# A change to a kernel

A Trainium2 kernel in raw Bass. Each change is traced through the code before it is run; then its result is given, and at the end why.

## The inputs

From the reference program:

~~~python
kernel_name = 'mk_xattn_ffn_d4_seqx_r4_e49ff5'
~~~

The reference program's inputs, by name, type and shape:

~~~text
x: float32 [8, 256, 256]
ctx_2048: float32 [8, 256, 512]
mask_BxS2_if0: int32 [8, 256]
mask_BxS2_fk1: float32 [8, 256]
L0_xattn_W_in: float32 [256, 256]
L0_xattn_b_in: float32 [256]
L0_xattn_g_res: float32 [256]
L0_xattn_g_init: float32 [512]
L0_ffn_g_info: float32 [12, 2, 256]
L0_ffn_W_qkv: float32 [256, 768]
L0_ffn_W_proj: float32 [256, 256]
L0_ffn_b_proj: float32 [256]
L1_xattn_w_qkv: float32 [768, 256]
L1_xattn_w_proj: float32 [256, 256]
L1_xattn_b_proj: float32 [256]
L1_ffn_router_w: float32 [8, 256]
L1_ffn_w1: float32 [256, 3072]
L1_ffn_w2: float32 [3072, 256]
L2_xattn_Wq: float32 [256, 1024]
L2_xattn_Wkv: float32 [512, 2048]
L2_xattn_null_kv: float32 [2, 64]
L2_xattn_Wout: float32 [1024, 256]
L2_xattn_ln_scale: float32 [256]
L2_xattn_ln_bias: float32 [256]
L2_ffn_k0: bool [512, 1024]
L2_ffn_k1: bool [1024, 1024]
L2_ffn_k2: bool [1024, 256]
L2_ffn_s0: float32 []
L2_ffn_s1: float32 []
L2_ffn_s2: float32 []
L3_xattn_W_src: float32 [512, 512]
L3_xattn_b_src: float32 [512]
L3_xattn_W_tgt: float32 [256, 256]
L3_xattn_b_tgt: float32 [256]
L3_xattn_W_out: float32 [256, 512]
L3_xattn_b_out: float32 [256]
L3_ffn_in_proj_w: float32 [768, 256]
L3_ffn_in_proj_b: float32 [768]
L3_ffn_out_proj_w: float32 [256, 256]
L3_ffn_out_proj_b: float32 [256]
L3_ffn_ln1_g: float32 [256]
L3_ffn_ln1_b: float32 [256]
L3_ffn_ln2_g: float32 [256]
L3_ffn_ln2_b: float32 [256]
L3_ffn_wg: float32 [256, 8]
L3_ffn_w1: float32 [8, 256, 1024]
L3_ffn_b1: float32 [8, 1024]
L3_ffn_w2: float32 [8, 1024, 256]
L3_ffn_b2: float32 [8, 256]
~~~

## The kernel

This version passes the check below. Parts that the changes do not touch are left out, as marked.

~~~python
from contextlib import ExitStack
import math
import numpy as np
import concourse.bass as bass
from concourse import mybir
STAGES = 8
F32 = mybir.dt.float32
BF16 = mybir.dt.bfloat16
I32 = mybir.dt.int32
U32 = mybir.dt.uint32
U8 = mybir.dt.uint8
ALU = mybir.AluOpType
# ... lines 13 to 15 left out
B, N, D = 8, 256, 256
T = B * N
P = 128
KD = D // P
# ... lines 20 to 22 left out
KC = DC // P
# ... lines 24 to 60 left out
def build(nc, A, out):
    top = ExitStack()
    with top:
        g = Program()
        g.nc, g.A = nc, A
        def sb(name, shape, dt=F32, ctx=top):
            return ctx.enter_context(nc.sbuf_tensor(name, shape, dt))
# ... lines 68 to 76 left out
        g.sb, g.sem = sb, sem
        g.bank = [top.enter_context(nc.psum_tensor(f"bank{i}", [P, 512], F32)) for i in range(8)]
        g.X = sb("X", [P, KD, T])
        g.XN = sb("XN", [P, KD, T])
# ... lines 81 to 147 left out
def layer_norm_phase(g, tag, src=None, dst=None, gain=None, shift=None, resid=None, rms_gain=None, eps=None,
# ... lines 149 to 155 left out
    S = Program()
    (S.mean_ready, S.centred, S.squared, S.var_ready, S.std_ready, S.rstd_ready, S.spread, S.normed) = (
        g.sem(f"{tag}_{n}") for n in names)
# ... lines 159 to 161 left out
    with nc.Block() as block:
# ... lines 163 to 208 left out
        def _(v):
            with v.Fori(0, NG // 2) as pair:
# ... lines 211 to 233 left out
                for j in range(2):
                    v.wait_ge(S.spread, gi + j + 1)
                    for k in range(KD):
# ... lines 237 to 248 left out
                        else:
                            done = v.scalar_tensor_tensor(g.ln_sq[:, j, k], g.ln_cent[:, j, k], gain[:, k:k + 1],
# ... lines 251 to 260 left out
def depool_layer(g):
    nc, A = g.nc, g.A
    ident, iota, chan = g.c("ident"), g.c("iota"), g.c("chan")
    with ExitStack() as ctx:
        sb = lambda n, s, dt=F32: g.sb("dp_" + n, s, dt, ctx)
        W = sb("W", [P, KD, D])
        bias = sb("bias", [P, KD])
# ... lines 268 to 341 left out
        with nc.Block() as block:
# ... lines 343 to 395 left out
            def _(pe):
                with pe.Fori(0, NG) as gi:
                    pe.wait_ge(us, 5 * gi + 5)
                    for m in range(KD):
# ... lines 400 to 402 left out
                        for bb in range(2):
                            for c in range(2):
                                mm = pe.matmul(g.bank[m][:, bb * N:(bb + 1) * N], u[:, 2 * bb + c, m * P:(m + 1) * P],
                                               gd[:, c, bb * N:(bb + 1) * N], start=False,
# ... lines 407 to 419 stand in the diff
    FILLS = NB
    HF = 256 // dh
    RF = HF // (2 * per)
    FB = heads // HF
    OC = heads * dh // P
# ... lines 425 to 431 stand in the diff
    spreadS = sb("spread", [P, 2, 512])
    outT = sb("outT", [P, OC, N])
    (scored, maxed, exped, turned, copied_v, copied_a, ready, freed_v, freed_a, valued, inverted, widened, scaled) = (
        g.sem(f"{tag}_{n}") for n in ("scored", "maxed", "exped", "turned", "copied_by_vector", "copied_by_scalar",
                                      "shared_ready", "freed_by_vector", "freed_by_scalar", "valued", "inverted",
                                      "widened", "scaled"))
    ld = [g.sem(f"{tag}_loaded{j}") for j in range(2)] if n_loads else None
    S = [g.bank[u] for u in range(4)]
# ... lines 440 to 449 left out
    if reg is not None:
# ... lines 451 to 457 left out
        rout = sb("rout", [P, KD, REG])
# ... lines 459 to 481 stand in the diff
            return front[use[2]][0]
# ... lines 483 to 485 left out
    ready_at, freed_at, counts = {}, {}, {"v": 0, "a": 0}
    for n, use in enumerate(order):
        ready_at[use] = n + 1
        counts[freer(use)] += 1
        freed_at[use] = counts[freer(use)]
    def wait_freed(eng, use):
        eng.wait_ge(freed_v if freer(use) == "v" else freed_a, freed_at[use])
    def wait_front(eng, b):
        for who in "va":
            last = [("front", b, k) for k in range(len(front)) if front[k][0] == who]
            if last:
                wait_freed(eng, last[-1])
    def shared_bank(use):
        n = ready_at[use] - 1
        return g.bank[n % 4] if n < len(first) else M
    with nc.Block() as block:
# ... lines 502 to 524 left out
        def _(pe):
            pe.wait_ge(wl, 16 * n_weights)
            def scores(n):
                b, r = divmod(n, R)
                if r == 0:
# ... lines 530 to 546 stand in the diff
            def turn(n, f):
                fill = FILLS * n + f
                last = f if NB == 4 else 2 * f + 1
                pe.wait_ge(exped, 4 * n + last + 1)
                if fill >= 2:
                    pe.wait_ge(copied_v if f % 2 == 0 else copied_a, (fill - 2) // 2 + 1)
                for j in range(4):
                    u, blk = (f, j) if NB == 4 else (2 * f + j // 2, j % 2)
# ... lines 555 to 580 stand in the diff
            def shared(use):
# ... lines 582 to 637 left out
                mm.then_inc(ready, 1)
            for use in first:
                shared(use)
# ... lines 641 to 672 stand in the diff
                    return
                bank = shared_bank(use)
                if use[0] == "reg":
                    act.wait_ge(reg_maxed, use[1] + 1)
                    e = act.activation(rp[:], bank[0:RN, 0:N], ACT.Exp, bias=rst[:, 0:1], accum_out=rst[:, 1:2])
                else:
                    act.wait_ge(ready, ready_at[use])
                    if use[0] == "front":
                        e = front[use[2]][2](act, bank, use[1])
                    elif use[0] == "spread":
                        e = act.activation(spreadS[:, use[1] % 2], bank[:], ACT.Copy)
                    else:
                        e = act.activation(pnT[:], bank[0:heads, 0:N], ACT.Copy)
                e.then_inc(freed_a, 1)
            for use in first:
                shared(use)
            for n in range(NR + 3):
# ... lines 690 to 703 stand in the diff
            def maxima(n, u):
                v.wait_ge(scored, 4 * n + u + 1)
                v.tensor_reduce(nmax[:, n % 2, u], S[u][:, 0:W].rearrange("p (h k) -> p h k", h=per),
# ... lines 707 to 713 stand in the diff
                v.reciprocal(inv[:, f % 2], sums[:, f % 2]).then_inc(inverted, 1)
# ... lines 715 to 718 left out
                if null is not None:
                    b, fb = divmod(f, FB)
                    v.wait_ge(inverted, f + 1)
                    v.wait_ge(null_taken, RF * (f + 1))
                    v.tensor_tensor(pn[:, b % 2, :, fb * HF:(fb + 1) * HF].rearrange("p i (r a) -> p i r a", a=2),
                                    pnull[:, f % 2].rearrange("p r i a -> p i r a"),
                                    inv[:, f % 2].rearrange("p i (r a) -> p i r a", a=2), ALU.mult)\
# ... lines 726 to 732 stand in the diff
                if reg is not None:
                    wait_freed(v, ("reg", b, 3))
                    v.wait_ge(scaled, 2 * f + 1)
                    v.tensor_tensor(outT[:, :, 0:REG], outT[:, :, 0:REG], rout[:], ALU.add).then_inc(scaled, 1)
# ... lines 737 to 744 left out
            def shared(use):
                bank = shared_bank(use)
                if use[0] == "reg" and use[2] == 0:
                    v.wait_ge(ready, ready_at[use])
                    v.tensor_reduce(rst[:, 0:1], bank[0:RN, 0:N], AX.X, ALU.max, negate=True).then_inc(reg_maxed, 1)
                if freer(use) != "v":
                    return
                v.wait_ge(ready, ready_at[use])
                if use[0] == "front":
                    e = front[use[2]][2](v, bank, use[1])
                elif use[0] == "project":
                    e = finish(v, bank, use[1])
                elif use[0] == "null_product":
                    e = v.tensor_copy(nvw[:], bank[0:heads, 0:D])
                elif use[2] == 1:
                    e = v.tensor_copy(rpT[:].rearrange("p c n -> p (c n)"), bank[:, 0:2 * RN])
                elif use[2] == 2:
                    e = v.scalar_tensor_tensor(ro[:], bank[0:RN, 0:N], rst[:, 2:3], g.c("regblk")[0:RN, :],
                                               ALU.mult, ALU.mult)
                else:
                    e = v.tensor_copy(rout[:].rearrange("p m r -> p (m r)"), bank[:, 0:KD * REG])
                e.then_inc(freed_v, 1)
                if use[0] == "reg" and use[2] == 1:
                    v.wait_ge(freed_a, freed_at[("reg", use[1], 0)])
                    v.reciprocal(rst[:, 2:3], rst[:, 1:2]).then_inc(reg_inverted, 1)
                    v.wait_ge(reg_inverted, use[1] + 1)
            for use in first:
# ... lines 772 to 786 stand in the diff
                    scale((n - 2) // RF)
def register_attention_layer(g):
    nc, A = g.nc, g.A
    with ExitStack() as ctx:
        sb = lambda n, s, dt=F32: g.sb("ra_" + n, s, dt, ctx)
        Wqkv = sb("Wqkv", [P, KD, 3 * D])
        Wp = sb("Wp", [P, KD, D])
        bias = sb("bias", [P, KD])
        wl, wp = g.sem("rs_weights"), g.sem("ra_weights")
# ... lines 796 to 918 left out
        qz = sb("qz", [P, 2, 2, KD, N])
        kk = sb("k", [P, 2, KD, N])
        vz = sb("vz", [P, 2, 2, 2 * D])
        vv = sb("v", [P, 2, 2, D])
        rmask = sb("rmask", [2, 16 * REG], BF16)
        made, cleared = g.sem("ra_made"), g.sem("ra_cleared")
        with nc.Block() as block:
# ... lines 926 to 929 left out
                v.memset(rmask[0:1], 0.0).then_inc(made, 1)
# ... lines 931 to 938 stand in the diff
        def k_of(h, i, b):
            s = 32 * ((h % 8) // 2)
            return kk[s:s + 32, b % 2, h // 8, :]
        def mask(i, b, hs):
            r = 32 * ((hs[0] % 8) // 2)
# ... lines 944 to 951 stand in the diff
        for m in range(KD):
            for k in range(chunks):
                mm = pe.matmul(bank[:, m * N:(m + 1) * N], W[:, k, m * P:(m + 1) * P], outT[:, k],
                               start=(k == 0), stop=(k == chunks - 1 and extra is None))
            if extra is not None:
                mm = pe.matmul(bank[:, m * N:(m + 1) * N], extra[0][:, m * P:(m + 1) * P], extra[1][:],
                               start=False, stop=True)
        return mm
    return product
def add_to_stream(g, bias):
    def finish(v, bank, b):
        for m in range(KD):
            x = g.X[:, m, b * N:(b + 1) * N]
            f = v.scalar_tensor_tensor(x, bank[:, m * N:(m + 1) * N], bias[:, m:m + 1], x, ALU.add, ALU.add)
# ... lines 966 to 1000 stand in the diff
    nc, A = g.nc, g.A
    with ExitStack() as ctx:
        sb = lambda n, s, dt=F32: g.sb("ca_" + n, s, dt, ctx)
        Wqkv = sb("Wqkv", [P, KD, 3 * D])
        Wp = sb("Wp", [P, KD, D])
        bias = sb("bias", [P, KD])
        qz = sb("qz", [P, 2, 2, KD, N])
        kk = sb("k", [P, 2, KD, 2 * N])
        vv = sb("v", [P, 2, 4, 2 * D])
        wl, zeroed = g.sem("ca_weights"), g.sem("ca_zeroed")
# ... lines 1011 to 1014 left out
        def prepare(po):
            for j in range(2):
                po.memset(vv[:, j, 2:4], 0.0).then_inc(zeroed, 1)
            po.wait_ge(zeroed, 2)
        layer_norm_phase(g, "n1x", prefetch=prefetch, prepare=prepare)
        def load(sp, b):
            yield sp.dma_start(kk[:, b % 2, :, 0:N], feature_rows(A["ctx"][0:D, b * N:(b + 1) * N]))
# ... lines 1022 to 1038 stand in the diff
    nc, A = g.nc, g.A
    E, WIDTHS = 8, [256] * 4 + [512] * 4
# ... lines 1041 to 1046 left out
        sb = lambda n, s, dt=F32: g.sb("rf_" + n, s, dt, ctx)
# ... lines 1048 to 1062 left out
        hh = sb("hh", [P, 3, GT])
        wl, xc, rp, ee, rv, cp, cc, hp, ra, rcd, hd, y, done = (g.sem("rf_" + n) for n in (
            "weights", "group_copied", "logits", "exp", "route_step", "spread", "spread_copied", "hidden", "relu",
            "weighted", "squared", "output", "group_done"))
# ... lines 1067 to 1180 left out
def null_attention_layer(g):
    nc, A = g.nc, g.A
    H, DH = 16, 64
    INNER = H * DH
    IC = INNER // P
    with ExitStack() as outer:
        gain = g.sb("na_gain", [P, KD], F32, outer)
        shift = g.sb("na_shift", [P, KD], F32, outer)
        with ExitStack() as ctx:
            sb = lambda n, s, dt=F32: g.sb("na_" + n, s, dt, ctx)
            Wq = sb("Wq", [P, KD, INNER])
            Wkv = sb("Wkv", [P, KC, 2 * INNER])
            Wo = sb("Wo", [P, IC, D])
            cxT = sb("cxT", [P, 2, KC, N])
# ... lines 1195 to 1209 left out
            def prepare(po):
                po.wait_ge(nkl, 32)
                for j in range(2):
                    po.tensor_copy(kk[:, j, :, N], nk[:]).then_inc(placed, 1)
                po.wait_ge(placed, 2)
            layer_norm_phase(g, "n2x", prefetch=prefetch, prepare=prepare)
# ... lines 1216 to 1236 stand in the diff
                    def v_product(pe, bank, b, t=t, half=half):
                        for k in range(KC):
                            mm = pe.matmul(bank[:], cxT[:, b % 2, k, t * P:(t + 1) * P],
                                           Wkv[:, k, INNER + half * 512:INNER + (half + 1) * 512],
                                           start=(k == 0), stop=(k == KC - 1))
                        return mm
                    def v_take(eng, bank, b, t=t, half=half):
                        return eng.tensor_copy(vv[:, b % 2, t, half * 512:(half + 1) * 512], bank[:])
                    front.append(("v", v_product, v_take, True))
            def load_after(sp, b, ready, ready_at, valued, R):
                sp.wait_ge(ready, ready_at[("front", b, len(front) - 1)])
# ... lines 1248 to 1253 stand in the diff
                             lambda h: ((h % 4) // 2, (h % 2) * DH, DH, True, True),
                             project(Wo, IC), finish, wl, 6, load=load, n_loads=1, load_after=load_after,
                             null={"values": nv, "out": Wo})
# ... lines 1257 to 1270 left out
        sb = lambda n, s, dt=F32: g.sb("sf_" + n, s, dt, ctx)
# ... lines 1272 to 1306 left out
        xc, st, sp0, hp, ha, s1, hs, y, done = (g.sem("sf_" + n) for n in (
            "group_copied", "x_split", "x_parts", "hidden", "relu", "h_split", "h_parts", "output", "group_done"))
# ... lines 1309 to 1369 left out
def masked_attention_layer(g):
    nc, A = g.nc, g.A
    H, DH = 8, 32
    with ExitStack() as ctx:
        sb = lambda n, s, dt=F32: g.sb("ma_" + n, s, dt, ctx)
        Ws = sb("Ws", [P, KC, 2 * D])
        Wt = sb("Wt", [P, KD, D])
        Wo = sb("Wo", [P, 2 * KD, D])
        bs = sb("bs", [P, 4])
        bt = sb("bt", [P, KD])
        bo = sb("bo", [P, KD])
        bv = sb("bv", [1, D])
        mrow = sb("mrow", [P, T])
        mrows = sb("mrows", [P, T])
        mcol = sb("mcol", [P, T // P])
        drop = sb("drop", [P, T], BF16)
        cxT = sb("cxT", [P, 2, KC, N])
        qq = sb("q", [P, 2, KD, N])
        kk = sb("k", [P, 2, KD, N])
        vv = sb("v", [P, 3, 2, D])
        wl, ml, st = g.sem("ma_weights"), g.sem("mk_loaded"), g.sem("mk_step")
        def prefetch(sp):
# ... lines 1392 to 1399 left out
            sp.dma_start(bv[:], A["L3_xattn_b_src"][D:2 * D].unsqueeze(0)).then_inc(wl, 16)
        def prepare(po):
            po.wait_ge(ml, 32)
            po.tensor_scalar(drop[:], mrow[:], 0.0, -BIG, ALU.is_equal, ALU.mult).then_inc(st, 1)
            po.tensor_scalar(mrows[:], mrow[:], DH ** -0.5, None, ALU.mult).then_inc(st, 1)
            po.wait_ge(st, 2)
# ... lines 1406 to 1440 stand in the diff
            r = 32 * (hs[0] % 4)
            return g.onesb[r:r + 1, :], drop[r:r + 1, b * N:(b + 1) * N].unsqueeze(1).to_broadcast([1, 2, N])
        def product(pe, bank, outT, b, extra):
            for m in range(KD):
                for k in range(2 * KD):
                    mm = pe.matmul(bank[:, m * N:(m + 1) * N], Wo[:, k, m * P:(m + 1) * P],
# ... lines 1447 to 1453 stand in the diff
                         lambda h: (h // 4, (h % 4) * DH, DH, True, True),
                         product, add_to_stream(g, bo), wl, 7, mask=mask, load=load, n_loads=1, load_after=load_after)
def position_attention_layer(g):
    nc, A = g.nc, g.A
    H, DH, NP = 4, 64, 16
    with ExitStack() as outer:
# ... lines 1460 to 1462 left out
        with ExitStack() as ctx:
            sb = lambda n, s, dt=F32: g.sb("pa_" + n, s, dt, ctx)
            W = sb("W", [P, KD, 3 * D])
            Wo = sb("Wo", [P, KD, D])
            bi = sb("bi", [P, 6])
            bo = sb("bo", [P, KD])
            bv = sb("bv", [1, D])
# ... lines 1470 to 1483 left out
            def prepare(po):
                for half in range(2):
                    r = 64 * half
                    po.tensor_copy(pq[r:r + NP], g.c("posq")[0:NP, :]).then_inc(made, 1)
                    for c in range(2):
# ... lines 1489 to 1517 stand in the diff
            def finish(v, bank, b):
                for m in range(KD):
                    for i in range(2):
                        c0 = m * N + i * P
                        o = Y[:, m].rearrange("p (l n) -> p l n", l=B)[:, :, (2 * b + i) * NP:(2 * b + i + 1) * NP]
                        f = v.scalar_tensor_tensor(o, bank[:, c0:c0 + P].rearrange("p (l n) -> p l n", l=B),
                                                   bo[:, m:m + 1], g.XN[:, m, b * N + i * P:b * N + (i + 1) * P]
                                                   .rearrange("p (l n) -> p l n", l=B), ALU.add, ALU.add)
# ... lines 1526 to 1532 stand in the diff
                             lambda h: (h // 2, (h % 2) * DH, DH, True, True),
# ... lines 1534 to 1820 left out
~~~

## The check

Each version is built for the chip and then run in the instruction-level simulator with its race detector on. The run must end, and the outputs must be finite and agree with the reference within bounds. A version can fail by a data race, a semaphore race, a deadlock, NaN or inf, wrong values, a read of memory that it has not written, or a refusal by the build. The simulator fills memory that was never written with NaN and refuses most reads of bytes that still belong to an earlier tile.

## Change 1, to the kernel above

~~~diff
--- before.py
+++ after.py
@@ -407,13 +407,15 @@
                                                stop=(c == 1 and bb == 1), skip_group_check=True)
                     mm.then_inc(mm2, 1)
                     pe.wait_ge(done, gi + 1)
-def attention_stream(g, ctx, tag, heads, dh, rounds, keys, front, q_of, k_of, v_of, slot_of, project, finish, wl,
-                     n_weights, mask=None, own_keys=False, load=None, n_loads=0, load_after=None, null=None, reg=None):
+def attention_stream(g, ctx, tag, heads, dh, groups, keys, front, front_at, q_of, k_of, v_of, slot_of, project, finish,
+                     wl, n_weights, mask=None, own_keys=False, load=None, n_loads=0, load_after=None, null=None, reg=None):
     nc = g.nc
     ident = g.c("ident")
-    R = len(rounds)
+    GA = len(groups[0])
+    VR = 2 if GA == 4 else 1
+    R = VR * len(groups)
     NR = B * R
-    per = len(rounds[0][0])
+    per = len(groups[0][0])
     W = per * keys
     KC = 1 if own_keys else keys // P
     NB = per * KC
@@ -425,7 +427,7 @@
     sb = lambda n, s, dt=F32: g.sb(f"{tag}_{n}", s, dt, ctx)
     nmax = sb("nmax", [P, 2, 4, per])
     prob = sb("prob", [P, 2, 4, W])
-    pT = sb("pT", [P, 2, 2 * NB, 2, P])
+    pT = sb("pT", [P, 2, GA * NB, 2, P])
     sums = sb("sums", [P, 2, 2, HF])
     inv = sb("inv", [P, 2, 2, HF])
     wide = sb("wide", [P, 2, 2, HF, dh])
@@ -459,23 +461,28 @@
         reg_made, reg_maxed, reg_inverted = (g.sem(f"{tag}_{n}") for n in ("reg_queries", "reg_maxed", "reg_inverted"))
     def local(h):
         return h % HF
+    def unit(n, u):
+        r = n % R
+        return (r % 2, u, groups[r // 2][u]) if GA == 4 else (u // 2, u % 2, groups[r][u % 2])
+    def values_due(n):
+        return 2 <= n <= NR + 1 and (n - 2) % VR == VR - 1
     first = [("null_product",)] if null is not None else []
     first += [("front", 0, k) for k in range(len(front))]
     slots = []
     for n in range(NR + 3):
         b, r = divmod(n, R)
         uses = []
+        if 2 <= n < NR + 2 and (n - 2) % RF == RF - 1:
+            uses.append(("spread", (n - 2) // RF))
         if n >= R + 2 and (n - R - 2) % R == 0:
             uses.append(("project", (n - R - 2) // R))
-        if n >= 2 and n < NR + 2 and (n - 2) % RF == RF - 1:
-            uses.append(("spread", (n - 2) // RF))
         if null is not None and n >= R + 1 and (n - R - 1) % R == 0:
             uses.append(("null", (n - R - 1) // R))
         if reg is not None and n < NR:
             uses.append(("reg", b, r))
         if b + 1 < B:
-            uses += [("front", b + 1, k) for k in range(len(front)) if k * R // len(front) == r]
-        slots.append([uses[p::FILLS + 1] for p in range(FILLS + 1)])
+            uses += [("front", b + 1, k) for k in range(len(front)) if front_at[k] == r]
+        slots.append([uses[2::3], uses[0::3], uses[1::3]])
     order = first + [use for iteration in slots for slot in iteration for use in slot]
     def freer(use):
         if use[0] == "front":
@@ -530,17 +537,18 @@
                     wait_front(pe, b)
                     if n_loads:
                         pe.wait_ge(ld[b % 2], 16 * n_loads * (b // 2 + 1))
-                for i in range(2):
-                    for a in range(2):
+                for u0 in range(0, 4, GA):
+                    for u in range(u0, u0 + GA):
+                        i, a, hs = unit(n, u)
                         if n > 0:
-                            pe.wait_ge(exped, 4 * (n - 1) + 2 * i + a + 1)
+                            pe.wait_ge(exped, 4 * (n - 1) + u + 1)
                         if mask is not None:
-                            ml, mr = mask(i, b, rounds[r][a])
-                            pe.matmul(S[2 * i + a][:, 0:W], ml, mr, start=True, stop=False, skip_group_check=True)
+                            ml, mr = mask(i, b, hs)
+                            pe.matmul(S[u][:, 0:W], ml, mr, start=True, stop=False, skip_group_check=True)
                     for hh in range(per):
-                        for a in range(2):
-                            h = rounds[r][a][hh]
-                            mm = pe.matmul(S[2 * i + a][:, hh * keys:(hh + 1) * keys], q_of(h, i, b), k_of(h, i, b),
+                        for u in range(u0, u0 + GA):
+                            i, a, hs = unit(n, u)
+                            mm = pe.matmul(S[u][:, hh * keys:(hh + 1) * keys], q_of(hs[hh], i, b), k_of(hs[hh], i, b),
                                            start=(mask is None), stop=(hh == per - 1), skip_group_check=True)
                             if hh == per - 1:
                                 mm.then_inc(scored, 1)
@@ -555,26 +563,26 @@
                     c0 = (blk // KC) * keys + (blk % KC) * P
                     mm = pe.transpose(TB[f % 2][:, j * P:(j + 1) * P], prob[:, n % 2, u, c0:c0 + P], ident)
                 mm.then_inc(turned, 1)
-            def values(n):
-                b, r = divmod(n, R)
-                f, r2 = divmod(n, RF)
-                fills = FILLS * n + FILLS
+            def values(w):
+                b, r = divmod(VR * w, R)
+                f = VR * w // RF
+                fills = FILLS * VR * (w + 1)
                 pe.wait_ge(copied_v, fills // 2)
                 pe.wait_ge(copied_a, fills // 2)
-                if r2 == 0 and f > 0:
+                if VR * w % RF == 0 and f > 0:
                     pe.wait_ge(scaled, f if reg is None else 2 * (f - 1) + 1)
                 for hh in range(per):
                     for c in range(2 if own_keys else KC):
-                        for a in range(2):
-                            h = rounds[r][a][hh]
+                        for a in range(GA):
+                            h = groups[r // VR][a][hh]
                             m, s, rows, begins, ends = slot_of(h)
                             if own_keys:
                                 o = O[s:s + rows, m * N + c * P:m * N + (c + 1) * P]
-                                p = pT[:, n % 2, a * NB + hh, c]
+                                p = pT[:, w % 2, a * NB + hh, c]
                                 begin = end = True
                             else:
                                 o = O[s:s + rows, m * N:(m + 1) * N]
-                                p = pT[:, n % 2, a * NB + hh * KC + c].rearrange("p i q -> p (i q)")
+                                p = pT[:, w % 2, a * NB + hh * KC + c].rearrange("p i q -> p (i q)")
                                 begin, end = begins and c == 0, ends and c == KC - 1
                             mm = pe.matmul(o, v_of(h, c, b), p, start=begin, stop=end, skip_group_check=True)
                 mm.then_inc(valued, 1)
@@ -641,32 +649,48 @@
             for n in range(NR + 3):
                 if n < NR:
                     scores(n)
-                for p in range(FILLS + 1):
-                    for use in slots[n][p]:
+                for use in slots[n][0]:
+                    shared(use)
+                if 1 <= n <= NR:
+                    turn(n - 1, 0)
+                    turn(n - 1, 1)
+                if FILLS == 4:
+                    if values_due(n):
+                        values((n - 2) // VR)
+                    else:
+                        for use in slots[n][1]:
+                            shared(use)
+                    if 1 <= n <= NR:
+                        turn(n - 1, 2)
+                        turn(n - 1, 3)
+                    if values_due(n):
+                        for use in slots[n][1]:
+                            shared(use)
+                else:
+                    for use in slots[n][1]:
                         shared(use)
-                    if p < FILLS and 1 <= n <= NR:
-                        turn(n - 1, p)
-                if 2 <= n <= NR + 1:
-                    values(n - 2)
+                    if values_due(n):
+                        values((n - 2) // VR)
+                for use in slots[n][2]:
+                    shared(use)
         @block.scalar
         def _(act):
             act.wait_ge(wl, 16 * n_weights)
             def exps(n, u):
-                b, r = divmod(n, R)
-                i, a = divmod(u, 2)
+                i, a, hs = unit(n, u)
                 f = n // RF
                 act.wait_ge(maxed, 4 * n + u + 1)
                 if null is not None and n >= 2:
                     act.wait_ge(null_taken, n - 1)
                 for hh in range(per):
-                    hl = local(rounds[r][a][hh])
+                    hl = local(hs[hh])
                     e = act.activation(prob[:, n % 2, u, hh * keys:(hh + 1) * keys],
                                        S[u][:, hh * keys:(hh + 1) * keys], ACT.Exp, bias=nmax[:, n % 2, u, hh:hh + 1],
                                        accum_out=sums[:, f % 2, i, hl:hl + 1])
                 e.then_inc(exped, 1)
             def copy_turned(n, f):
                 act.wait_ge(turned, FILLS * n + f + 1)
-                o = pT[:, n % 2, (f % 2) * NB:(f % 2 + 1) * NB, f // 2] if NB == 4 else pT[:, n % 2, :, f]
+                o = pT[:, n // 2 % 2, 4 * f:4 * f + 4, n % 2] if GA == 4 else pT[:, n % 2, :, f]
                 act.activation(o, TB[f % 2][:].rearrange("p (j q) -> p j q", j=4), ACT.Copy).then_inc(copied_a, 1)
             def shared(use):
                 if freer(use) != "a":
@@ -690,14 +714,32 @@
                 if n < NR:
                     exps(n, 0)
                     exps(n, 1)
-                for p in range(FILLS + 1):
-                    for use in slots[n][p]:
+                for use in slots[n][0]:
+                    shared(use)
+                if FILLS == 4:
+                    if 1 <= n <= NR:
+                        copy_turned(n - 1, 1)
+                    if n < NR:
+                        exps(n, 2)
+                        exps(n, 3)
+                    if not values_due(n):
+                        for use in slots[n][1]:
+                            shared(use)
+                    if 1 <= n <= NR:
+                        copy_turned(n - 1, 3)
+                    if values_due(n):
+                        for use in slots[n][1]:
+                            shared(use)
+                else:
+                    if n < NR:
+                        exps(n, 2)
+                        exps(n, 3)
+                    if 1 <= n <= NR:
+                        copy_turned(n - 1, 1)
+                    for use in slots[n][1]:
                         shared(use)
-                    if p % 2 == 0 and p < FILLS and n < NR:
-                        for u in ((2 + p // 2,) if FILLS == 4 else (2, 3)):
-                            exps(n, u)
-                    if p % 2 == 1 and 1 <= n <= NR:
-                        copy_turned(n - 1, p)
+                for use in slots[n][2]:
+                    shared(use)
         @block.vector
         def _(v):
             v.wait_ge(wl, 16 * n_weights)
@@ -707,7 +749,7 @@
                                 AX.X, ALU.max, negate=True).then_inc(maxed, 1)
             def copy_turned(n, f):
                 v.wait_ge(turned, FILLS * n + f + 1)
-                o = pT[:, n % 2, (f % 2) * NB:(f % 2 + 1) * NB, f // 2] if NB == 4 else pT[:, n % 2, :, f]
+                o = pT[:, n // 2 % 2, 4 * f:4 * f + 4, n % 2] if GA == 4 else pT[:, n % 2, :, f]
                 v.tensor_copy(o, TB[f % 2][:].rearrange("p (j q) -> p j q", j=4)).then_inc(copied_v, 1)
             def invert(f):
                 v.wait_ge(exped, 4 * RF * (f + 1))
@@ -726,7 +768,7 @@
                      .then_inc(null_scaled, 1)
             def scale(f):
                 b, fb = divmod(f, FB)
-                v.wait_ge(valued, RF * (f + 1))
+                v.wait_ge(valued, RF // VR * (f + 1))
                 wait_freed(v, ("spread", f))
                 v.tensor_tensor(outT[:, 2 * fb:2 * fb + 2].rearrange("p m q -> p (m q)"), O[:], spreadS[:, f % 2],
                                 ALU.mult).then_inc(scaled, 1)
@@ -772,15 +814,31 @@
                 shared(use)
             for n in range(NR + 3):
                 if n < NR:
-                    for u in range(4):
+                    for u in range(2 if FILLS == 4 else 4):
                         maxima(n, u)
                     if reg is not None and n % R == 0:
                         reg_queries(n // R)
-                for p in range(FILLS + 1):
-                    for use in slots[n][p]:
+                for use in slots[n][0]:
+                    shared(use)
+                if 1 <= n <= NR:
+                    copy_turned(n - 1, 0)
+                if FILLS == 4:
+                    if n < NR:
+                        maxima(n, 2)
+                        maxima(n, 3)
+                    if not values_due(n):
+                        for use in slots[n][1]:
+                            shared(use)
+                    if 1 <= n <= NR:
+                        copy_turned(n - 1, 2)
+                    if values_due(n):
+                        for use in slots[n][1]:
+                            shared(use)
+                else:
+                    for use in slots[n][1]:
                         shared(use)
-                    if p % 2 == 0 and p < FILLS and 1 <= n <= NR:
-                        copy_turned(n - 1, p)
+                for use in slots[n][2]:
+                    shared(use)
                 if 1 <= n <= NR and (n - 1) % RF == RF - 1:
                     invert((n - 1) // RF)
                 if 2 <= n <= NR + 1 and (n - 2) % RF == RF - 1:
@@ -931,8 +989,8 @@
             @block.gpsimd
             def _(po):
                 po.memset(vz[:], 0.0).then_inc(cleared, 1)
-        front = qkv_front(g, Wqkv, qz, g.c("even16"), lambda b: kk[:, b % 2], lambda b, t: vz[:, b % 2, t],
-                          lambda b, t: vv[:, b % 2, t])
+        front = qkv_front(g, Wqkv, qz, g.c("even16"), lambda b: kk[:, b % 2], lambda b: vz[:, b % 2],
+                          lambda b: vv[:, b % 2])
         def q_of(h, i, b):
             s = 32 * ((h % 8) // 2)
             return qz[s:s + 32, b % 2, h % 2, h // 8, i * P:(i + 1) * P]
@@ -944,8 +1002,8 @@
             return qm[r:r + 2, b * N + i * P:b * N + (i + 1) * P], km[r:r + 2, b].rearrange("c r n -> c (r n)")
         reg = {"q_mask": rmask[:], "k_mask": lambda b: km[0:2, b, 0], "k": lambda k, b: kk[:, b % 2, k],
                "v": lambda c, b: vv[:, b % 2, c], "q": lambda s, b: qz[:, b % 2, s, :, 0:REG]}
-        attention_stream(g, ctx, "ra", 16, 16, [[[4 * r, 4 * r + 1], [4 * r + 2, 4 * r + 3]] for r in range(4)], N,
-                         front, q_of, k_of, lambda h, c, b: vz[:, b % 2, c, 32 * h:32 * h + 32], pair_slot,
+        groups = [[[8 * m + 2 * a, 8 * m + 2 * a + 1] for a in range(4)] for m in range(2)]
+        attention_stream(g, ctx, "ra", 16, 16, groups, N, front, (0, 2, 3), q_of, k_of, lambda h, c, b: vz[:, b % 2, c, 32 * h:32 * h + 32], pair_slot,
                          project(Wp, KD), add_to_stream(g, bias), wp, 2, mask=mask, reg=reg)
 def project(W, chunks):
     def product(pe, bank, outT, b, extra):
@@ -966,35 +1024,35 @@
         return f
     return finish
 def qkv_front(g, Wqkv, qz, even, keys_of, values_of, plain_values_of=None):
-    front = []
-    for m in range(2 * KD):
-        def product(pe, bank, b, m=m):
+    def two_chunks(first):
+        def product(pe, bank, b):
+            for m in range(KD):
+                for k in range(KD):
+                    mm = pe.matmul(bank[:, m * N:(m + 1) * N], Wqkv[:, k, (first + m) * P:(first + m + 1) * P],
+                                   g.XN[:, k, b * N:(b + 1) * N], start=(k == 0), stop=(k == KD - 1))
+            return mm
+        return product
+    def take_queries(v, bank, b):
+        for s in range(2):
+            o = v.tensor_scalar(qz[:, b % 2, s].rearrange("p m n -> p (m n)"), bank[:], even[:, s:s + 1], None, ALU.mult)
+        return o
+    def take_keys(act, bank, b):
+        return act.activation(keys_of(b), bank[:].rearrange("p (m n) -> p m n", m=KD), ACT.Copy)
+    def value_product(pe, bank, b):
+        for t in range(2):
             for k in range(KD):
-                mm = pe.matmul(bank[:, 0:N], Wqkv[:, k, m * P:(m + 1) * P], g.XN[:, k, b * N:(b + 1) * N],
-                               start=(k == 0), stop=(k == KD - 1))
-            return mm
-        def take(eng, bank, b, m=m):
-            if m < KD:
-                for s in range(2):
-                    o = eng.tensor_scalar(qz[:, b % 2, s, m], bank[:, 0:N], even[:, s:s + 1], None, ALU.mult)
-                return o
-            return eng.activation(keys_of(b)[:, m - KD], bank[:, 0:N], ACT.Copy)
-        front.append(("v" if m < KD else "a", product, take, False))
-    for t in range(2):
-        def product(pe, bank, b, t=t):
-            for k in range(KD):
-                mm = pe.matmul(bank[:, 0:D], g.XN[:, k, b * N + t * P:b * N + (t + 1) * P], Wqkv[:, k, 2 * D:3 * D],
-                               start=(k == 0), stop=(k == KD - 1))
-            return mm
-        def take(eng, bank, b, t=t):
-            pairs = values_of(b, t).rearrange("p (a x) -> p a x", x=64)
-            of = bank[:, 0:D].rearrange("p (a x) -> p a x", x=32)
-            if plain_values_of is not None:
-                eng.tensor_copy(plain_values_of(b, t), bank[:, 0:D])
-            eng.tensor_copy(pairs[:, :, 0:16], of[:, :, 0:16])
-            return eng.tensor_copy(pairs[:, :, 48:64], of[:, :, 16:32])
-        front.append(("v", product, take, False))
-    return front
+                mm = pe.matmul(bank[:, t * D:(t + 1) * D], g.XN[:, k, b * N + t * P:b * N + (t + 1) * P],
+                               Wqkv[:, k, 2 * D:3 * D], start=(k == 0), stop=(k == KD - 1))
+        return mm
+    def take_values(v, bank, b):
+        pairs = values_of(b).rearrange("p t (a x) -> p (t a) x", x=64)
+        of = bank[:].rearrange("p (a x) -> p a x", x=32)
+        if plain_values_of is not None:
+            v.tensor_copy(plain_values_of(b), bank[:].rearrange("p (t d) -> p t d", t=2))
+        v.tensor_copy(pairs[:, :, 0:16], of[:, :, 0:16])
+        return v.tensor_copy(pairs[:, :, 48:64], of[:, :, 16:32])
+    return [("v", two_chunks(0), take_queries, False), ("a", two_chunks(KD), take_keys, False),
+            ("v", value_product, take_values, False)]
 def pair_slot(h):
     return h // 8, 32 * ((h % 8) // 2), 32, h % 2 == 0, h % 2 == 1
 def context_attention_layer(g):
@@ -1022,17 +1080,16 @@
             yield sp.dma_start(vv[:, b % 2, 0:2],
                                A["ctx_values"][b * N:(b + 1) * N, :].rearrange("(t p) d -> p t d", p=P))
         def load_after(sp, b, ready, ready_at, valued, R):
-            sp.wait_ge(valued, R * (b + 1))
-        front = qkv_front(g, Wqkv, qz, g.c("even16"), lambda b: kk[:, b % 2, :, N:2 * N], lambda b, t: vv[:, b % 2, 2 + t])
+            sp.wait_ge(valued, R // 2 * (b + 1))
+        front = qkv_front(g, Wqkv, qz, g.c("even16"), lambda b: kk[:, b % 2, :, N:2 * N], lambda b: vv[:, b % 2, 2:4])
         def q_of(h, i, b):
             s = 32 * ((h % 8) // 2)
             return qz[s:s + 32, b % 2, h % 2, h // 8, i * P:(i + 1) * P]
         def k_of(h, i, b):
             s = 32 * ((h % 8) // 2)
             return kk[s:s + 32, b % 2, h // 8, :]
-        rounds = [[[8 * m + 4 * half + odd], [8 * m + 4 * half + 2 + odd]]
-                  for m in range(2) for odd in range(2) for half in range(2)]
-        attention_stream(g, ctx, "ca", 16, 16, rounds, 2 * N, front, q_of, k_of,
+        groups = [[[8 * m + 2 * a + odd] for a in range(4)] for m in range(2) for odd in range(2)]
+        attention_stream(g, ctx, "ca", 16, 16, groups, 2 * N, front, (0, 4, 6), q_of, k_of,
                          lambda h, c, b: vv[:, b % 2, c, 32 * h:32 * h + 32], pair_slot,
                          project(Wp, KD), add_to_stream(g, bias), wl, 3, load=load, n_loads=2, load_after=load_after)
 def routed_ffn_layer(g):
@@ -1216,21 +1273,25 @@
             def load(sp, b):
                 yield sp.dma_start(cxT[:, b % 2], feature_rows(A["ctx"][:, b * N:(b + 1) * N]))
             front = []
-            for m in range(IC):
-                def q_product(pe, bank, b, m=m):
-                    for k in range(KD):
-                        mm = pe.matmul(bank[:, 0:N], Wq[:, k, m * P:(m + 1) * P], g.XN[:, k, b * N:(b + 1) * N],
-                                       start=(k == 0), stop=(k == KD - 1))
+            for m0 in range(0, IC, 2):
+                def q_product(pe, bank, b, m0=m0):
+                    for m in range(2):
+                        for k in range(KD):
+                            mm = pe.matmul(bank[:, m * N:(m + 1) * N], Wq[:, k, (m0 + m) * P:(m0 + m + 1) * P],
+                                           g.XN[:, k, b * N:(b + 1) * N], start=(k == 0), stop=(k == KD - 1))
                     return mm
-                def q_take(eng, bank, b, m=m):
-                    return eng.tensor_scalar(qq[:, b % 2, m], bank[:, 0:N], DH ** -0.5, None, ALU.mult)
-                def k_product(pe, bank, b, m=m):
-                    for k in range(KC):
-                        mm = pe.matmul(bank[:, 0:N], Wkv[:, k, m * P:(m + 1) * P], cxT[:, b % 2, k],
-                                       start=(k == 0), stop=(k == KC - 1))
+                def q_take(eng, bank, b, m0=m0):
+                    return eng.tensor_scalar(qq[:, b % 2, m0:m0 + 2].rearrange("p m n -> p (m n)"), bank[:], DH ** -0.5,
+                                             None, ALU.mult)
+                def k_product(pe, bank, b, m0=m0):
+                    for m in range(2):
+                        for k in range(KC):
+                            mm = pe.matmul(bank[:, m * N:(m + 1) * N], Wkv[:, k, (m0 + m) * P:(m0 + m + 1) * P],
+                                           cxT[:, b % 2, k], start=(k == 0), stop=(k == KC - 1))
                     return mm
-                def k_take(eng, bank, b, m=m):
-                    return eng.activation(kk[:, b % 2, m, 0:N], bank[:, 0:N], ACT.Copy)
+                def k_take(eng, bank, b, m0=m0):
+                    return eng.activation(kk[:, b % 2, m0:m0 + 2, 0:N], bank[:].rearrange("p (m n) -> p m n", m=2),
+                                          ACT.Copy)
                 front += [("v", q_product, q_take, False), ("a", k_product, k_take, True)]
             for t in range(2):
                 for half in range(2):
@@ -1248,6 +1309,7 @@
             def finish(v, bank, b):
                 return v.tensor_copy(g.XN[:, :, b * N:(b + 1) * N], bank[:].rearrange("p (m n) -> p m n", m=KD))
             attention_stream(g, ctx, "na", H, DH, [[[2 * r], [2 * r + 1]] for r in range(H // 2)], N + 1, front,
+                             [k * 8 // 12 for k in range(12)],
                              lambda h, i, b: qq[(h % 2) * DH:(h % 2 + 1) * DH, b % 2, h // 2, i * P:(i + 1) * P],
                              lambda h, i, b: kk[(h % 2) * DH:(h % 2 + 1) * DH, b % 2, h // 2, :],
                              lambda h, c, b: vv[:, b % 2, c, h * DH:(h + 1) * DH],
@@ -1406,35 +1468,41 @@
         layer_norm_phase(g, "n3x", prefetch=prefetch, prepare=prepare)
         def load(sp, b):
             yield sp.dma_start(cxT[:, b % 2], feature_rows(A["ctx"][:, b * N:(b + 1) * N]))
-        front = []
-        for m in range(KD):
-            def q_product(pe, bank, b, m=m):
+        def q_product(pe, bank, b):
+            for m in range(KD):
                 for k in range(KD):
-                    mm = pe.matmul(bank[:, 0:N], Wt[:, k, m * P:(m + 1) * P], g.XN[:, k, b * N:(b + 1) * N],
-                                   start=(k == 0), stop=(k == KD - 1))
-                return mm
-            def q_take(eng, bank, b, m=m):
-                return eng.scalar_tensor_tensor(qq[:, b % 2, m], bank[:, 0:N], bt[:, m:m + 1],
-                                                mrows[:, b * N:(b + 1) * N], ALU.add, ALU.mult)
-            def k_product(pe, bank, b, m=m):
+                    mm = pe.matmul(bank[:, m * N:(m + 1) * N], Wt[:, k, m * P:(m + 1) * P],
+                                   g.XN[:, k, b * N:(b + 1) * N], start=(k == 0), stop=(k == KD - 1))
+            return mm
+        def q_take(v, bank, b):
+            for m in range(KD):
+                o = v.scalar_tensor_tensor(qq[:, b % 2, m], bank[:, m * N:(m + 1) * N], bt[:, m:m + 1],
+                                           mrows[:, b * N:(b + 1) * N], ALU.add, ALU.mult)
+            return o
+        def k_product(pe, bank, b):
+            for m in range(KD):
                 for k in range(KC):
-                    mm = pe.matmul(bank[:, 0:N], Ws[:, k, m * P:(m + 1) * P], cxT[:, b % 2, k],
+                    mm = pe.matmul(bank[:, m * N:(m + 1) * N], Ws[:, k, m * P:(m + 1) * P], cxT[:, b % 2, k],
                                    start=(k == 0), stop=(k == KC - 1))
-                return mm
-            def k_take(eng, bank, b, m=m):
-                return eng.scalar_tensor_tensor(kk[:, b % 2, m], bank[:, 0:N], bs[:, m:m + 1],
-                                                mrow[:, b * N:(b + 1) * N], ALU.add, ALU.mult)
-            front += [("v", q_product, q_take, False), ("v", k_product, k_take, True)]
-        for t in range(2):
-            def v_product(pe, bank, b, t=t):
-                pe.matmul(bank[:, 0:D], g.c("ones")[0:1, :], bv[:], start=True, stop=False)
+            return mm
+        def k_take(v, bank, b):
+            for m in range(KD):
+                o = v.scalar_tensor_tensor(kk[:, b % 2, m], bank[:, m * N:(m + 1) * N], bs[:, m:m + 1],
+                                           mrow[:, b * N:(b + 1) * N], ALU.add, ALU.mult)
+            return o
+        def v_product(pe, bank, b):
+            for t in range(2):
+                pe.matmul(bank[:, t * D:(t + 1) * D], g.c("ones")[0:1, :], bv[:], start=True, stop=False)
                 for k in range(KC):
-                    mm = pe.matmul(bank[:, 0:D], cxT[:, b % 2, k, t * P:(t + 1) * P], Ws[:, k, D:2 * D],
+                    mm = pe.matmul(bank[:, t * D:(t + 1) * D], cxT[:, b % 2, k, t * P:(t + 1) * P], Ws[:, k, D:2 * D],
                                    start=False, stop=(k == KC - 1))
-                return mm
-            def v_take(eng, bank, b, t=t):
-                return eng.activation(vv[:, b % 3, t], bank[:, 0:D], ACT.Copy, scale=mcol[:, 2 * b + t:2 * b + t + 1])
-            front.append(("a", v_product, v_take, True))
+            return mm
+        def v_take(act, bank, b):
+            for t in range(2):
+                o = act.activation(vv[:, b % 3, t], bank[:, t * D:(t + 1) * D], ACT.Copy,
+                                   scale=mcol[:, 2 * b + t:2 * b + t + 1])
+            return o
+        front = [("v", q_product, q_take, False), ("v", k_product, k_take, True), ("a", v_product, v_take, True)]
         def load_after(sp, b, ready, ready_at, valued, R):
             sp.wait_ge(ready, ready_at[("front", b, len(front) - 1)])
         def mask(i, b, hs):
@@ -1447,7 +1515,7 @@
                                    g.XN[:, k, b * N:(b + 1) * N] if k < KD else outT[:, k - KD],
                                    start=(k == 0), stop=(k == 2 * KD - 1))
             return mm
-        attention_stream(g, ctx, "ma", H, DH, [[[0, 4], [1, 5]], [[2, 6], [3, 7]]], N, front,
+        attention_stream(g, ctx, "ma", H, DH, [[[h, h + 4] for h in range(4)]], N, front, (0, 0, 1),
                          lambda h, i, b: qq[(h % 4) * DH:(h % 4 + 1) * DH, b % 2, h // 4, i * P:(i + 1) * P],
                          lambda h, i, b: kk[(h % 4) * DH:(h % 4 + 1) * DH, b % 2, h // 4, :],
                          lambda h, c, b: vv[:, b % 3, c, h * DH:(h + 1) * DH],
@@ -1489,29 +1557,35 @@
                         po.tensor_copy(pk[r:r + NP, c], g.c("posk")[0:NP, :]).then_inc(made, 1)
                 po.wait_ge(made, 6)
             layer_norm_phase(g, "n3f", prefetch=prefetch, prepare=prepare, by_position=True)
-            front = []
-            for m in range(2 * KD):
-                def product(pe, bank, b, m=m):
+            def two_chunks(first):
+                def product(pe, bank, b):
+                    for m in range(KD):
+                        for k in range(KD):
+                            mm = pe.matmul(bank[:, m * N:(m + 1) * N], W[:, k, (first + m) * P:(first + m + 1) * P],
+                                           g.XN[:, k, b * N:(b + 1) * N], start=(k == 0), stop=(k == KD - 1))
+                    return mm
+                return product
+            def take_queries(v, bank, b):
+                for m in range(KD):
+                    o = v.tensor_scalar(qq[:, b % 2, m], bank[:, m * N:(m + 1) * N], bi[:, m:m + 1], DH ** -0.5,
+                                        ALU.add, ALU.mult)
+                return o
+            def take_keys(act, bank, b):
+                for m in range(KD):
+                    o = act.activation(kk[:, b % 2, m], bank[:, m * N:(m + 1) * N], ACT.Identity,
+                                       bias=bi[:, KD + m:KD + m + 1])
+                return o
+            def v_product(pe, bank, b):
+                for t in range(2):
+                    pe.matmul(bank[:, t * D:(t + 1) * D], g.c("ones")[0:1, :], bv[:], start=True, stop=False)
                     for k in range(KD):
-                        mm = pe.matmul(bank[:, 0:N], W[:, k, m * P:(m + 1) * P], g.XN[:, k, b * N:(b + 1) * N],
-                                       start=(k == 0), stop=(k == KD - 1))
-                    return mm
-                def take(eng, bank, b, m=m):
-                    if m < KD:
-                        return eng.tensor_scalar(qq[:, b % 2, m], bank[:, 0:N], bi[:, m:m + 1], DH ** -0.5,
-                                                 ALU.add, ALU.mult)
-                    return eng.activation(kk[:, b % 2, m - KD], bank[:, 0:N], ACT.Identity, bias=bi[:, m:m + 1])
-                front.append(("v" if m < KD else "a", product, take, False))
-            for t in range(2):
-                def v_product(pe, bank, b, t=t):
-                    pe.matmul(bank[:, 0:D], g.c("ones")[0:1, :], bv[:], start=True, stop=False)
-                    for k in range(KD):
-                        mm = pe.matmul(bank[:, 0:D], g.XN[:, k, b * N + t * P:b * N + (t + 1) * P], W[:, k, 2 * D:3 * D],
-                                       start=False, stop=(k == KD - 1))
-                    return mm
-                def v_take(eng, bank, b, t=t):
-                    return eng.tensor_copy(vv[:, b % 4, t], bank[:, 0:D])
-                front.append(("v", v_product, v_take, False))
+                        mm = pe.matmul(bank[:, t * D:(t + 1) * D], g.XN[:, k, b * N + t * P:b * N + (t + 1) * P],
+                                       W[:, k, 2 * D:3 * D], start=False, stop=(k == KD - 1))
+                return mm
+            def v_take(v, bank, b):
+                return v.tensor_copy(vv[:, b % 4].rearrange("p t d -> p (t d)"), bank[:])
+            front = [("v", two_chunks(0), take_queries, False), ("a", two_chunks(KD), take_keys, False),
+                     ("v", v_product, v_take, False)]
             def mask(i, b, hs):
                 r = 64 * (hs[0] % 2)
                 return pq[r:r + NP, :], pk[r:r + NP].rearrange("c r n -> c (r n)")
@@ -1526,7 +1600,7 @@
                 return f
             def rows(h):
                 return slice((h % 2) * DH, (h % 2 + 1) * DH)
-            attention_stream(g, ctx, "pa", H, DH, [[[0, 2], [1, 3]]], P, front,
+            attention_stream(g, ctx, "pa", H, DH, [[[0, 2], [1, 3]]], P, front, (0, 0, 0),
                              lambda h, i, b: qq[rows(h), b % 2, h // 2, i * P:(i + 1) * P],
                              lambda h, i, b: kk[rows(h), b % 2, h // 2, i * P:(i + 1) * P],
                              lambda h, c, b: vv[:, b % 4, c, h * DH:(h + 1) * DH],
~~~

### Trace

1. Hunks in order.
- `attention_stream` signature: `groups`, `front_at`, `GA`, `VR`, `R`, `per`.
- `pT` becomes `[P, 2, GA * NB, 2, P]`.
- `unit`, `values_due`, `uses` order (spread before project), three slots `[uses[2::3], uses[0::3], uses[1::3]]`.
- `scores`: banks `S[0..3]`, semaphore `scored`.
- `values`: bank O, `valued` once per `VR` rounds.
- PE, scalar and vector main loops: new places for slots, turns, copies and maxima.
- `copy_turned` destinations; `scale` waits `RF // VR * (f + 1)`.
- ra, ca, na, ma and pa fronts: two chunks per use fill all 512 columns of the shared bank; `load_after` of ca; group lists.

2. Parameters by hand.
- ra: GA 4, R 4, per 2, NB 4, RF 4.
- ca: GA 4, R 8, per 1, NB 4, RF 8.
- na: GA 2, R 8, NB 2, RF 2.
- ma: GA 4, R 2, per 2, NB 4, RF 2.
- pa: GA 2, VR 1, R 1, per 2, own keys, NB 2, HF 4, RF 1, NR 8.
`pT` grows from 16 to 32 KiB in ra, ca and ma. The total cannot be formed from the printed lines; the printed ra tensors together with X and XN stay far below 208 KiB.

3. `scores`. For GA 4, `unit(n, u)` gives `i = r % 2`, `a = u`. ra heads 8m+2a and 8m+2a+1 start at partition 32a and write `S[a]`. The Trainium skill's PSUM page warns of different row tiles in one bank; here each row tile has its own bank. The waits `4 * (n - 1) + u + 1` precede each bank's first write, and `scored` rises in u order. This closes.

4. `pT`. For GA 4, fill f holds unit f, blocks 0..3, and goes to `4 * f:4 * f + 4, n % 2`; `values` reads `a * NB + hh * KC + c`, the same index. For GA 2, `u = 2 * f + j // 2` gives index j and `i = f`; this matches too. Buffer reuse: `copy_turned(2w+2, ...)` overwrites the buffer of `values(w-1)`. That was issued by PE in iteration 2w+1, before `turn(2w+2, 0)`, whose `turned` the copier awaits. Matmuls complete in program order by the Trainium skill's tensor engine page. Closed.

5. `values` counts. ra w=0 waits 4*2*1/2 = 4 in both copied semaphores: two rounds of two copies each. w=1, due at n=5, waits 8, which is rounds 0 to 3. Last: w=15 waits 64, due at n=33. `valued` reaches 2 per image in ra, 4 in ca and 1 in ma. `scale` waits `RF // VR * (f + 1)` = 2, 4 and 1 times (f+1), and ca's `R // 2 * (b + 1)` is 4(b+1). All agree. ca's even heads start O at w=0 and odd heads add at w=1 with no start in between, so the accumulation holds.

6. Could a loop deadlock? At odd n with GA 4, PE runs values, turns 2 and 3, then slot 1; vector runs slot 1 after copy 2, scalar after copy 3. At even n all run slot 1 before those copies. The waited item is always issued earlier on its engine, so no cycle shows.

7. Front contents. `bank[:]` is 512 columns, equal to 2N. Each half starts with `start=True` after the previous half has finished. `bi[:, KD + m:...]` equals the old `bi[:, m]` for m in 2..3. `values_of(b)` of ra and ca is [P, 2, 512]; `(t a)` gives 16 pairs of 64, matching 512/32. Values close.

8. `outT` with spread now before project: in pa, `scale(n-2)` overwrites it while `project(n-3)` reads it in the same iteration. Vector runs `shared(("project", n-3))` with a wait on `ready` before reaching `scale` at the iteration's end. Closed.

9. Does `wait_front` still cover every front use? It takes `last[-1]`, the highest k per engine, and waits only for that one's `freed_at`. This needs the highest k to come last in `order` among its engine's uses, or another wait to cover the rest. The slots are now a rotation, index 2 first, so order must be listed.
- ra and ca: one front per iteration, in k order.
- na: r=4 has k6, k7 in slots 1, 2; k11 stands alone at r=7. The last `a` is k7 and the last `v` is k11. Fine.
- ma, n=4: uses are [project 0, front(3,0), front(3,1)], so order is (3,1), project, (3,0). Both fronts are `v`, and the wait names (3,1) only. However, `scores(6)` also waits on `exped` of round 5, hence on `maxed` increments of vector instructions queued after the (3,0) take. VectorE is a strict FIFO by the Trainium skill, and iteration 5 also puts two more uses through the single bank M. The gap is one full iteration; no certain failure here.

10. pa, R=1, `front_at` (0, 0, 0).
- n=0: [f0, f1, f2] gives order f2, f0, f1. `f1` is `a` and awaited, and it follows f0 through bank M. The PE wait for that bank is in left-out lines.
- n=2: `(n - 2) % RF == RF - 1` is 0 == 0, so spread 0 is first; project needs n >= 3. Uses: [spread 0, front(3,0), front(3,1), front(3,2)]. Slot 0 = [front(3,1)], slot 1 = [spread 0, front(3,2)], slot 2 = [front(3,0)]. The query product is last of all.

11. Follow PE into n=3. After `values(0)` it issues the product of front(3,0) into M, then immediately `scores(3)`. `wait_front(pe, 3)` asks `freed_v` for front(3,2), which is one count below front(3,0), and `freed_a` for front(3,1). Next comes `exped` 4*2+u+1, rounds up to 2. `exps(2, u)` needs `maxima(2, u)`, which vector runs at the top of its iteration 2, before any slot. None of these follows vector's `take_queries` for b=3, the last shared use of iteration 2. PE's next use of M comes after `scores(3)`.

12. Bytes: `take_queries` writes `qq[:, b % 2, m]` = `qq[:, 1, m]`; `scores(3)` reads `qq[rows(h), 1, h // 2, ...]`. The mask matmuls do not wait for it. Vector must still see `ready` and then run two `tensor_scalar` writes, while PE can already stream the matmul. Could the front(3,0) `ready` order this? It orders PE before vector, not vector before PE. The read and the write are unordered on every schedule.

13. From n=3 on: [spread, project, f0, f1, f2] gives order f0, spread, f1, project, f2, so f2 is last and images 4..7 are covered. Only image 3 is exposed; one is enough for the race detector. `qq[:, 1]` holds image 1's queries, so stale finite values rather than NaN would be read.

14. Weighing: indices, counts and loop order close; the `wait_front` assumption breaks in pa at n=2, certain from the printed lines. The forecast is a data race on `qq` between vector's write for image 3 and PE's scores, met ahead of any comparison of values.

Verdict before the run: it fails with a data race (chance of passing: 5 in 100).

### Result

The version failed with a data race.

~~~text
RaceCondition: Single-core race (core 0)
WRITE(pa_q) without proper synchronization with prior op READ(pa_q) which is PE instruction #8443, but this WRITE is only synchronized with PE instructions through #8440.
Prior Instruction I-19003 :  PE Matmult out=[dt.float32@bank0_set:[[512, 128], [1, 128]]] in=[dt.float32@pa_k_set+512:[[1024, 64], [1, 128]], dt.float32@pa_q_set+512:[[1024, 64], [1, 128]]] start_tensor_calc=False stop_tensor_calc=False tile_size=(64, 128) tile_position=(0, 0) 
Current Instruction I-19600 : DVE TensorScalarPtr wait:S[pa_shared_ready]>=13 out=[dt.float32@pa_q_set+512:[[1024, 128], [1, 256]]] in=[dt.float32@bank6_set:[[512, 128], [1, 256]], dt.float32@pa_bi_set:[[6, 128], [1, 1]], 0.125] op0=AluOpType.add reverse0=False op1=AluOpType.mult reverse1=False apply_transpose=False is_tensor_scalar_addr=False is_scalar_tensor_tensor=False is_tensor_tensor_scan=False negate_second_output=False 
~~~

## Trying a fix

Steps 9 to 12 found it: `pa_shared_ready` >= 13 is `front(3,0)`, whose DVE write at `pa_q` +512 waits on PE only through #8440; #8443 is `scores(3)` reading it. `last[-1]` must become the use freed last, curing `ma` too.

~~~diff
--- before.py
+++ after.py
@@ -502,5 +502,5 @@
             last = [("front", b, k) for k in range(len(front)) if front[k][0] == who]
             if last:
-                wait_freed(eng, last[-1])
+                wait_freed(eng, max(last, key=lambda use: freed_at[use]))
     def shared_bank(use):
         n = ready_at[use] - 1
~~~

Each engine frees its uses in `order`, so the largest `freed_at` covers every front of the image. In `pa`, `scores(3)` now waits for `take_queries`, whose vector queue needs PE only through iteration 2, so no cycle appears. Values and space stay as they were. The remaining risk is a later fault in `pa`, or wrong values, that the race stopped the run from showing. Chance of passing: 87 in 100.

The patched version passed the check.

The passing run bears out the cause, and the patch cures the fault; it was not run on a chip. It gives up the overlap of `scores(3)` with `take_queries`. "curing `ma` too" says too much: by step 9 the `exped` waits already order the read in `scores(6)`, so the new wait there adds no needed order. `load_after` in `na` and `ma` also takes the highest k, which does come last there.

## Why change 1 failed

The deciding rule comes from the code: `freed_at` counts follow `order`, not k, so a wait for the highest k covers an engine's other fronts only if that use is freed last.

Before the change, image 3's last use was a value front behind both query fronts in bank M. Its product likely waited for M to be freed; those lines are left out.

The fault is real on a chip too: the engines run in parallel and meet only at semaphores, so PE can read image 1's queries (not run).

The trace in hindsight. The forecast before the run was right. Steps 10 to 12 decided it and hold: they derived the order with front 0 last, found the awaited count one short, and named the buffer and both engines. The message shows the buffer, both engines and `pa_shared_ready` >= 13, which is front 0 as the last use of iteration 2; the awaited count follows from the code.

The result supports step 12's point that `ready` orders PE before vector only. Step 10's account of iteration 0 rested on the left-out wait for M, and step 13's claim that only image 3 is exposed needs it too.

The passing run of the patched version supports the closings of steps 3 to 8, since the repair leaves the slots and the `freed_at` counts alone. Step 6's order for odd n is wrong at n = 1 only: `values_due(1)` is false, so all three engines run slot 1 as at even n, and its conclusion stands. It does not test step 9's view that `ma` is covered, because the new `wait_front` waits for front 0's take of image 3 there too; that view rests on the step's own argument through `exped` and `maxed`.

To carry over. When a change regroups or rotates work whose completion is awaited through a per-engine count, list the issue order for each iteration shape, the start-up ones included, and check that the awaited item has the highest count, not merely the highest index, or that another wait covers the rest.
